# A change to a kernel

A Trainium2 kernel in raw Bass. Each change is traced through the code before it is run; then its result is given, and at the end why.

## The inputs

From the reference program:

~~~python
kernel_name = 'mk_hybrid_d1_jaxref_r8_9e6b59'
~~~

The reference program's inputs, by name, type and shape:

~~~text
L0_attn_a_x: float32 [8, 256, 256]
L0_attn_a_w_qkv: float32 [256, 768]
L0_attn_a_w_out: float32 [256, 256]
L0_attn_a_q_gain: float32 [16]
L0_attn_b_key: float32 [2, 256, 256]
L0_attn_b_value: float32 [2, 256, 256]
L0_attn_b_Wqkv: float32 [768, 256]
L0_attn_b_Wproj: float32 [256, 256]
L0_attn_b_bproj: float32 [256]
L0_ffn_router_w: float32 [256, 64]
L0_ffn_router_bias: float32 [64]
L0_ffn_wg: float32 [64, 256, 64]
L0_ffn_wu: float32 [64, 256, 64]
L0_ffn_wd: float32 [64, 64, 256]
L0_ffn_swg: float32 [2, 256, 256]
L0_ffn_swu: float32 [2, 256, 256]
L0_ffn_swd: float32 [2, 256, 256]
~~~

## The kernel

This version passes the check below. Parts that the changes do not touch are left out, as marked.

~~~python
from contextlib import ExitStack
import numpy as np
import concourse.bass as bass
from concourse import mybir
F32 = mybir.dt.float32
BF16 = mybir.dt.bfloat16
I32 = mybir.dt.int32
U32 = mybir.dt.uint32
ALU = mybir.AluOpType
ACT = mybir.ActivationFunctionType
AX = mybir.AxisListType
P = 128
B, S, D = 8, 256, 256
# ... lines 14 to 18 left out
H, HD = 16, 16
VW = 32
# ... lines 21 to 24 left out
KR = len(TERMS) * HD
# ... lines 26 to 39 left out
        self.sem, self.per_run = sem, per_run
# ... lines 41 to 43 left out
def pipeline(eng, items, depth, unroll, step):
    first = 2 * depth
    loops = (items - first) // unroll
    flags = lambda s: [0 <= s - d < items for d in range(depth + 1)]
    for s in range(first):
        step(s, s % unroll, flags(s))
    with eng.Fori(0, loops) as i:
        for j in range(unroll):
            step(i * unroll + (first + j), (first + j) % unroll, [True] * (depth + 1))
    for s in range(first + loops * unroll, items + depth):
        step(s, s % unroll, flags(s))
def build(nc, t):
    with ExitStack() as ctx:
# ... lines 57 to 131 left out
        vb = [tmp[:, 4096 + 1024 * i:5120 + 1024 * i].rearrange("p (t h w) -> p t h w", t=TB, h=H) for i in range(3)]
# ... lines 133 to 189 left out
        v_done, v_out = signal("v_done", 8), signal("v_out", 8)
# ... lines 191 to 193 left out
        p1_ready, res_ready, p2_ready, p3_ready = (signal(n, 8) for n in ("p1_ready", "res_ready", "p2_ready", "p3_ready"))
        parts_stored = [signal(f"parts_stored{i}", 16 * 8 * B // 2) for i in range(2)]
        stack_in = [signal(f"stack_in{i}", 16 * len(TERMS) * 2 * (3 if i < 2 else 2)) for i in range(3)]
        vb_ready, vpad = signal("vb_ready", 8), signal("vpad", 1)
# ... lines 198 to 200 left out
        neg_out, neg_spread = signal("neg_out", 16), signal("neg_spread", 16)
# ... lines 202 to 215 left out
        sd_done, sx_added = signal("sd_done", 8), signal("sx_added", 8)
# ... lines 217 to 280 left out
        def _(sp):
# ... lines 282 to 301 left out
            for r in range(2):
                def store_parts(b):
                    sp.wait_ge(*p3_ready(r, b + 1))
                    dst = parts[b].rearrange("s q n -> (s q) n").rearrange("(d k h) n -> h d k n", d=HD, h=8)
                    for h8 in range(8):
                        sp.dma_start(dst[h8], pt[b % 2][HD * h8:HD * h8 + HD].rearrange("p s (c n) -> p (s c) n", c=4)
                                     ).then_inc(parts_stored[b % 2].sem, 16)
                def load_stack(b):
                    for side, dst in ((0, qs[b % 3]), (1, ks[b % 3])):
                        for n, term in enumerate(TERMS):
                            src = parts[b].rearrange("s q n -> (s q) n").rearrange("(d k h) n -> k d h n", d=HD, h=H)[term[side] * 2 + side]
                            sp.dma_start(dst[HD * n:HD * n + HD, :, :], src).then_inc(stack_in[b % 3].sem, 16)
                sp.wait_ge(*hot_ready(r, 1))
                for i in range(1, 3):
                    sp.dma_start(ks[i][KR:KM, :, :], ks[0][KR:KM, :, :]).then_inc(hot_ready.sem, 16)
                for b in range(B):
                    store_parts(b)
                    if b == 2:
                        sp.wait_ge(cast_done.sem, 1)
                    if b in (2, 4):
                        sp.wait_ge(*parts_stored[b // 2 - 1](r, 128))
                        load_stack(b // 2 - 1)
                for i in range(2):
                    sp.wait_ge(*parts_stored[i](r, 128 * B // 2))
                for b in range(2, B):
                    if b >= 3:
                        sp.wait_ge(*s2_done(r, (b - 2) * H))
                    load_stack(b)
                    if r == 0:
                        clear_tiles(b)
                if r == 0:
                    clear_tiles(0)
                    clear_tiles(1)
                def load_over(m):
                    i = m % RING
                    pv = sp.value_load(te[0:1, over_pair(m):over_pair(m) + 1], min_val=0, max_val=EMPTY)
                    for half, ev in enumerate((pv & (E - 1), (pv >> 7) & (E - 1))):
                        w = t["we"][bass.ds(ev, 1)].rearrange("e p n -> (e p) n")
                        sp.dma_start(over_gu[i][:, half, :], w[:, 0:4 * FF], cond=(pv & 127) < E).then_inc(over_in[i].sem, 16)
                        sp.dma_start(over_d[i][FF * half:FF * half + FF].rearrange("f (a n) -> f a n", a=2),
                                     w[:, 4 * FF:].rearrange("(a f) n -> f a n", a=2), cond=(pv & 127) < E).then_inc(over_in[i].sem, 16)
                sp.wait_ge(*s2_done(r, B * H))
                if r == 1:
                    sp.wait_ge(op1_done.sem, B)
                if r == 0:
                    sp.wait_ge(op_done.sem, B)
                for g in range(FSLOTS):
                    load_fixed(sp, g)
                if r == 0:
                    for b in range(B):
                        n = NTILE // B
                        sp.dma_start(yd.rearrange("(p a) d -> p a d", a=NTILE)[64:, b * n:b * n + n, :],
                                     zero[64:, :].rearrange("p (a d) -> p a d", a=1).broadcast_to([64, n, D])).then_inc(y_zeroed.sem, 16)
                sp.wait_ge(*te_ready(r, 1))
                for m in range(RING):
                    load_over(m)
                for m in range(RING, FIXED):
                    sp.wait_ge(*ed_done(r, 2 * (m - RING) + 2))
                    load_over(m)
            for i in range(0, NT, TB):
                sp.wait_ge(*g_used(1, (i + TB) * K))
                sp.dma_start(out_tiles[:, i:i + TB, :], X[:, i:i + TB, :]).then_inc(stored.sem, 16)
            sp.wait_ge(stored.sem, 16 * NT // TB)
        @block.gpsimd
        def _(pool):
            pool.memset(mhalf[:, :], -0.5).then_inc(vpad.sem, 1)
            pool.wait_ge(vpad.sem, 1)
            for r in range(2):
                def mark_heads(i):
                    pool.tensor_copy(ks[i][KR:KM, :, :], hot[KR:KM, :].rearrange("p (h o) -> p h o", o=1).broadcast_to([KM - KR, H, S])
                                     ).then_inc(hot_ready.sem, 1)
                def root_quarter(q):
                    tiles = slice(4 * q, 4 * q + 4)
                    pool.wait_ge(*ve_ready(r, q + 1))
                    pool.tensor_tensor(rstd[:, tiles], ve[:, tiles], mhalf[:, tiles], ALU.pow).then_inc(rstd_ready.sem, 1)
                if r == 0:
                    root_quarter(0)
                    root_quarter(1)
                    pool.wait_ge(cload_in.sem, 16 * 7)
                    pool.tensor_copy(cb[:, :], cload).then_inc(cast_done.sem, 1)
                    pool.wait_ge(cast_done.sem, 1)
                    mark_heads(0)
# ... lines 384 to 395 stand in the diff
                    if b >= 3:
                        pool.wait_ge(*pv_done(r, (b - 2) * 4))
# ... lines 398 to 404 stand in the diff
                    tiles, nth = slice(b * TB, b * TB + TB), (4 if r == 0 else 0) + b + 1
                    pool.wait_ge(*ve_ready(r, nth))
                    pool.tensor_tensor(rstd[:, tiles], ve[:, tiles], mhalf[:, tiles], ALU.pow).then_inc(rstd_ready.sem, 1)
                    pool.wait_ge(*rstd_ready(r, nth))
                    for i in range(b * TB, b * TB + TB):
# ... lines 410 to 423 stand in the diff
                        pool.wait_ge(*neg_spread(r, 2 * s + 1))
                        pool.tensor_tensor(xb, xb, bproj[:, :].rearrange("p (a d) -> p a d", a=1).broadcast_to([P, TB, D]),
                                           ALU.add).then_inc(bias_added.sem, 1)
                        pool.wait_ge(bias_added.sem, s + 1)
                    if s == 0:
                        for i in range(2):
                            pool.wait_ge(*parts_stored[i](r, 128 * B // 2))
                    if s >= 2 and r == 0:
                        pool.wait_ge(*neg_spread(r, min(2 * s + 1, 2 * B)))
                        normal_rows(s - 2)
                pool.wait_ge(*neg_spread(r, 2 * B))
                if r == 1:
                    for b in range(B):
                        normal_rows(b)
                pool.wait_ge(zeroed.sem, 16 * B)
                for i in range(NT):
                    if r == 0 and i == TB:
                        normal_rows(B - 1)
                    if i % 4 == 0:
                        pool.wait_ge(*slot_ready(r, i // 4 + 1))
                    for k in range(K):
                        pool.indirect_dma_start(xd[:, :], bass.IndirectOffsetOnAxis(ap=slot[:, i, k:k + 1], axis=0),
                                                xn_all[:, i, :], None).then_inc(scattered.sem, 16)
                def load_rows(s):
                    i = s % XRING
                    if s % 2 == 0:
                        pool.dma_start(xpair[i], rows_of(xd, s)).then_inc(xd_in[i].sem, 16)
                    else:
                        pv = pool.value_load(te[0:1, over_pair(s // 2):over_pair(s // 2) + 1], min_val=0, max_val=EMPTY)
                        pool.dma_start(xpair[i], rows_of(xd, s), cond=(pv & 127) < E).then_inc(xd_in[i].sem, 16)
                def store_over(s):
                    pv = pool.value_load(te[0:1, over_pair(s // 2):over_pair(s // 2) + 1], min_val=0, max_val=EMPTY)
                    pool.wait_ge(*ya_ready(r, s + 1))
                    pool.wait_ge(*yv_ready(r, s + 1))
                    pool.dma_start(rows_of(yd, s), ypair[s % YRING], cond=(pv & 127) < E).then_inc(y_out[s % YRING].sem, 16)
                pool.wait_ge(*te_ready(r, 1))
                pool.wait_ge(*scattered(r, 16 * NT * K))
                pool.wait_ge(y_zeroed.sem, 16 * B)
                for s in range(XRING):
                    load_rows(s)
                for s in range(PAIRS):
                    if s + XRING < PAIRS:
                        pool.wait_ge(*eT_done(r, s + 1))
                        load_rows(s + XRING)
                    if s >= 3 and s % 2 == 0:
                        store_over(s - 3)
                store_over(PAIRS - 3)
                store_over(PAIRS - 1)
                for i in range(YRING):
                    pool.wait_ge(*y_out[i](r, 16 * PAIRS // YRING))
                for b in range(B):
                    for m in range(TB * K):
                        n = b * TB * K + m
                        if n >= GRING:
                            pool.wait_ge(*g_used(r, n - GRING + 1))
                        pool.indirect_dma_start(gring[n % GRING], None, yd[:, :],
                                                bass.IndirectOffsetOnAxis(ap=slot[:, b * TB + m % TB, m // TB:m // TB + 1], axis=0)
                                                ).then_inc(g_in[n % GRING].sem, 16)
        @block.tensor
        def _(pe):
            pe.wait_ge(consts_in.sem, 16 * len(FIRST))
            def late_in(run, b, half):
                pe.wait_ge(*sg_ready(run, 2 * b + half))
                for w, bank in ((swg, ps[4]), (swu, ps[5])):
                    for j in range(2):
                        ch = half * 2 + j
                        for c in range(KC):
                            mm = pe.matmul(bank[:, j * S:(j + 1) * S], w[:, c, ch * P:(ch + 1) * P],
                                           xnt_all[:, c, b * S:b * S + S], start=(c == 0), stop=(c == KC - 1))
                mm.then_inc(gu_done.sem, 1)
            def late_out(run, b):
                pe.wait_ge(*sg_ready(run, 2 * b + 2))
                pe.wait_ge(*sx_added(run, b))
                for tt in range(TB):
                    for ch in range(SC):
                        mm = pe.matmul(ps[6][:, tt * D:(tt + 1) * D], late_g[(b - EARLY) % 2][:, ch, tt * P:(tt + 1) * P],
                                       swd[:, ch, :], start=(ch == 0), stop=(ch == SC - 1))
                mm.then_inc(sd_done.sem, 1)
            for r in range(2):
                if r == 1:
# ... lines 504 to 516 left out
                def project_step(s, i, has):
# ... lines 518 to 557 left out
                    if has[0]:
                        pe.wait_ge(*v_out(r, s))
# ... lines 560 to 575 left out
                else:
# ... lines 577 to 579 left out
                    for b in range(B):
# ... lines 581 to 584 left out
                        if b == 6:
                            pe.wait_ge(*sx_added(0, B))
# ... lines 587 to 592 left out
                def probs(b, h):
                    i = b % 3
                    if h % 8 == 0:
                        pe.wait_ge(*neg_spread(r, b * 2 + h // 8 + 1))
                    if h == 0 and b < 3:
                        pe.wait_ge(*hot_ready(r, 1 if b == 0 else 33))
                    if b == 0 and h == 0:
                        pe.wait_ge(*v_out(r, B))
# ... lines 601 to 609 left out
                def weigh(b, g, kb):
                    if kb == 0:
                        if g == 0:
                            pe.wait_ge(*vb_ready(r, b + 1))
# ... lines 614 to 616 left out
                    for j in range(4):
                        h = 4 * g + j
                        mm = pe.matmul(ps[4][32 * j:32 * j + VW, g % 2 * S + q0:g % 2 * S + S], vb[b % 3][:, kb, h, :],
# ... lines 620 to 686 left out
                for s in range(B + 2):
                    first, second, third = s < B, 1 <= s <= B, s >= 2
                    for h in range(H + 1):
                        if first and h < H and s * H + h >= early_scores:
# ... lines 691 to 707 left out
                        if first and h == 11:
# ... lines 709 to 756 left out
                def shared_out(s):
                    pe.wait_ge(*sg_ready(r, s * 2 + 2))
                    pe.wait_ge(*sx_added(r, s))
# ... lines 760 to 833 left out
        def _(act):
# ... lines 835 to 845 left out
            for r in range(2):
                if r == 1:
                    barrier(act, "act")
                def project_step(s, i, has):
# ... lines 850 to 868 left out
                    if has[0]:
# ... lines 870 to 873 left out
                        copy(v_all[:, bass.ds(s * TB, TB), :, :].rearrange("p t h d -> p (t h d)"), ps[3][:, :]).then_inc(v_out.sem, 1)
# ... lines 875 to 895 left out
                def keep_qk(b):
                    act.wait_ge(*res_ready(r, max(b - 1, 0)))
                    for side in range(2):
                        act.wait_ge(*qk_done(r, b * 2 + side + 1))
                        act.activation(qr[b % 2][:, side * 512:(side + 1) * 512], ps[1 + side][:, :], ACT.Copy,
                                       scale=HD ** -0.5 if side == 0 else 1.0).then_inc(qk_raw.sem, 1)
                    act.wait_ge(*qk_raw(r, b * 2 + 2))
                def keep_v(b):
                    act.wait_ge(*v_done(r, b + 1))
                    copy(v_all[:, b * TB:b * TB + TB, :, :].rearrange("p t h d -> p (t h d)"), ps[3][:, :]).then_inc(v_out.sem, 1)
# ... lines 906 to 929 left out
                def take_maxima(b, q):
                    act.wait_ge(*mT_done(r, b * 2 + q + 1))
                    act.wait_ge(*neg_spread(r, b * 2 + q - 1))
# ... lines 933 to 948 left out
                for s in range(B + 2):
                    first, second, third = s < B, 1 <= s <= B, s >= 2
                    for h in range(H):
# ... lines 952 to 961 left out
                        if first and h == 11:
# ... lines 963 to 1029 left out
        def _(dve):
# ... lines 1031 to 1090 left out
            def split_rest(b):
                dve.wait_ge(*p1_ready(1, b + 1))
                dve.wait_ge(*p2_ready(1, b))
                dve.wait_ge(*p3_ready(1, b))
                dve.tensor_tensor(res, qr[b % 2], pt[b % 2][:, 0, :], ALU.subtract).then_inc(res_ready.sem, 1)
            def split_last(b):
                dve.wait_ge(*p2_ready(1, b + 1))
                dve.tensor_tensor(pt[b % 2][:, 2, :], res, pt[b % 2][:, 1, :], ALU.subtract).then_inc(p3_ready.sem, 1)
# ... lines 1099 to 1107 left out
            def late_add(run, b):
                dve.wait_ge(*sd_done(run, b + 1))
                xb = X[:, b * TB:b * TB + TB, :]
                dve.tensor_tensor(xb, xb, ps[6][:, :].rearrange("p (t d) -> p t d", t=TB), ALU.add).then_inc(sx_added.sem, 1)
                dve.wait_ge(*sx_added(run, b + 1))
            for r in range(2):
# ... lines 1114 to 1126 left out
                def project_step(s, i, has):
# ... lines 1128 to 1159 left out
                    if has[2]:
# ... lines 1161 to 1164 left out
                        dve.wait_ge(*p3_ready(r, n))
# ... lines 1166 to 1169 left out
                        dve.tensor_tensor(part[:, 2, :], res, part[:, 1, :], ALU.subtract).then_inc(p3_ready.sem, 1)
# ... lines 1171 to 1217 left out
                def group(b, g):
# ... lines 1219 to 1223 left out
                    dve.reciprocal(rs3, o4[:, :, :, HD:HD + 1]).then_inc(rs_ready.sem, 1)
# ... lines 1225 to 1227 left out
                    else:
                        y4 = y_all.rearrange("p (b t) d -> p t b d", t=TB)[
                            :, :, (4 * g) % B:(4 * g) % B + 4, b * (2 * HD) + HD * (g // 2):b * (2 * HD) + HD * (g // 2) + HD]
                    dve.tensor_tensor(y4, o4[:, :, :, 0:HD], rs3.broadcast_to([P, TB, 4, HD]), ALU.mult).then_inc(y_ready.sem, 1)
# ... lines 1232 to 1339 left out
                for s in range(B + 2):
                    first, second, third = s < B, 1 <= s <= B, s >= 2
                    for h in range(H):
                        if first:
# ... lines 1344 to 1415 left out
                def add_shared(s):
# ... lines 1417 to 1419 left out
                    dve.tensor_tensor(xb, xb, ps[4][:, :].rearrange("p (t d) -> p t d", t=TB), ALU.add).then_inc(sx_added.sem, 1)
# ... lines 1421 to 1484 left out
def constants():
# ... lines 1486 to 1494 left out
    half = HD // 2
    rotm = np.zeros((P, P), np.float32)
    for m in range(P):
        rotm[m + half if m % HD < half else m - half, m] = -1.0 if m % HD < half else 1.0
# ... lines 1499 to 1503 left out
    headsum[np.arange(P), np.arange(P) // HD] = 1.0
    headsel = np.zeros((P, 2 * KC, P), np.float32)
    for c in range(2 * KC):
        headsel[32 * c + np.arange(P) // HD, c, np.arange(P)] = 1.0
# ... lines 1508 to 1511 left out
def layout(v):
# ... lines 1513 to 1515 left out
    w = g["L0_attn_a_w_qkv"].reshape(D, 3, H, HD)[:, :, EVEN_FIRST, :].reshape(D, 3 * D)
    a["wqk0"], a["wv0"] = chunked(w[:, :2 * D]), chunked(w[:, 2 * D:])
    a["wo0"] = chunked(g["L0_attn_a_w_out"].reshape(H, HD, D)[EVEN_FIRST].reshape(D, D))
    a["gain"] = np.repeat(g["L0_attn_a_q_gain"][EVEN_FIRST], HD).reshape(KC, P).T
    w = g["L0_attn_b_Wqkv"].reshape(H, 3, HD, D).transpose(3, 1, 0, 2).reshape(D, 3 * D)
# ... lines 1521 to 1544 left out
~~~

## The check

Each version is built for the chip and then run in the instruction-level simulator with its race detector on. The run must end, and the outputs must be finite and agree with the reference within bounds. A version can fail by a data race, a semaphore race, a deadlock, NaN or inf, wrong values, a read of memory that it has not written, or a refusal by the build. The simulator fills memory that was never written with NaN and refuses most reads of bytes that still belong to an earlier tile.

## Change 1, to the kernel above

~~~diff
--- before.py
+++ after.py
@@ -384,12 +384,11 @@
                     pool.wait_ge(*hot_ready(r, 1))
                     root_quarter(2)
                     root_quarter(3)
-                pool.wait_ge(*v_out(r, 8))
-                pool.wait_ge(*p3_ready(r, B))
-                for i in range(3):
-                    pool.memset(vb[i][:, :, :, HD:HD + 1], 1.0)
-                    pool.memset(vb[i][:, :, :, HD + 1:VW], 0.0).then_inc(vpad.sem, 1)
-                pool.wait_ge(vpad.sem, 1 + 3 * (r + 1))
+                def pad_values(first, last):
+                    for i in range(first, last):
+                        pool.memset(vb[i][:, :, :, HD:HD + 1], 1.0)
+                        pool.memset(vb[i][:, :, :, HD + 1:VW], 0.0).then_inc(vpad.sem, 1)
+                    pool.wait_ge(vpad.sem, 1 + 3 * r + last)
                 def copy_v(b):
                     if b >= 2:
                         pool.wait_ge(*neg_spread(r, b * 2 - 2))
@@ -398,7 +397,7 @@
                     pool.tensor_copy(vb[b % 3][:, :, :, 0:HD], v_all[:, b * TB:(b + 1) * TB, :, :]).then_inc(vb_ready.sem, 1)
                 def spread_maxima(b, q):
                     pool.wait_ge(*neg_out(r, b * 2 + q + 1))
-                    pool.wait_ge(*vb_ready(r, min(b + 2, B)))
+                    pool.wait_ge(*vb_ready(r, 1 if b == q == 0 and r == 1 else min(b + 2, B)))
                     pool.tensor_copy(qs[b % 3][KR:KM, 8 * q:8 * q + 8, :],
                                      negmax[KR:KM, q:q + 1, :].broadcast_to([KM - KR, 8, S])).then_inc(neg_spread.sem, 1)
                 def normal_rows(b):
@@ -410,14 +409,25 @@
                         pool.tensor_scalar(xn_all[:, i, :], X[:, i, :], mv[:, i, 0:1], rstd[:, i:i + 1],
                                            ALU.subtract, ALU.mult).then_inc(rp_ready.sem, 1)
                     pool.wait_ge(*rp_ready(r, b * TB + TB))
-                copy_v(0)
+                if r == 1:
+                    pool.wait_ge(*sx_added(0, B))
+                    pool.wait_ge(*v_out(r, 1))
+                    pad_values(0, 1)
+                    copy_v(0)
+                    spread_maxima(0, 0)
+                    pool.wait_ge(*neg_spread(r, 1))
+                pool.wait_ge(*v_out(r, 8))
+                pool.wait_ge(*p3_ready(r, B))
+                pad_values(r, 3)
+                if r == 0:
+                    copy_v(0)
                 copy_v(1)
                 for s in range(B + 1):
                     if s >= 1:
                         spread_maxima(s - 1, 1)
                         if s + 1 < B:
                             copy_v(s + 1)
-                    if s < B:
+                    if s < B and (s > 0 or r == 0):
                         spread_maxima(s, 0)
                     if s < B and r == 1:
                         xb = X[:, s * TB:s * TB + TB, :]
~~~

### Trace

1. Hunks, in order.
 - Hunk 1: the pool waits `v_out(r, 8)` and `p3_ready(r, B)` move later. The pad memsets of `vb[0..2]` become `pad_values(first, last)`, ending in a wait on `vpad`.
 - Hunk 2: `spread_maxima` waits for `vb_ready` 1 instead of 2 when b = q = 0 and r = 1. It touches `qs[0][KR:KM, 0:8]`, `negmax` and `neg_spread`.
 - Hunk 3: in run 1 the pool waits `sx_added(0, B)` and `v_out(1, 1)`, pads `vb[0]`, copies V block 0 and spreads the first maxima. Only then does it take the old two waits and pad `vb[1]` and `vb[2]`.
 - Hunk 3, loop: the call `spread_maxima(0, 0)` is skipped in run 1.

2. `vpad` arithmetic. The first memset of `mhalf` gives 1.
 - Run 0: `pad_values(0, 3)` adds 3 and waits 1 + 0 + 3 = 4.
 - Run 1: `pad_values(0, 1)` adds 1, total 5, and waits 1 + 3 + 1 = 5.
 - Run 1: `pad_values(1, 3)` adds 2, total 7, and waits 1 + 3 + 3 = 7.
 
 The removed wait was 1 + 3(r + 1), so 4 and 7. Totals and slots agree: each run pads 0, 1 and 2 once. Only the pool increments this semaphore in the printed lines.

3. Run 0 order. `v_out`, `p3_ready`, three pads, `copy_v(0)`, `copy_v(1)`, then the loop with `s > 0 or r == 0` true. The new conditional in `spread_maxima` yields `min(b + 2, B)` because r = 0. Run 0 is unchanged.

4. Are the maxima of run 1 spread once each? Before the loop (0,0) gives `neg_spread` 1 of the run. At s = 0 nothing is spread. At s = 1 come (0,1), `copy_v(2)` and (1,0), giving 2 and 3. At s = 7 come (6,1) and (7,0), giving 14 and 15. At s = 8 comes (7,1), giving 16. The end wait `neg_spread(r, 2 * B)` asks for 16.

5. `vb_ready` in run 1. `copy_v(0)` gives 1, which is what the early spread now waits for; the old value 2 would have hung, since `copy_v(1)` is issued later. At s = 1, (0,1) waits for 2, already issued by `copy_v(1)`. Then `copy_v(2)` gives 3, and (1,0) waits 3. At s = 7, (7,0) waits `min(9, 8)` = 8, after `copy_v(8 - 1)` issued at s = 6. Every wait is met by an earlier pool instruction.

6. Can the pool hang at `neg_out(1, 1)`, now reached before blocks 1 and 2 are padded? A producer would have to need something the pool issues later: `vb_ready` 2, `vpad` 7, `bias_added` or a later `neg_spread`. In the earlier order the same producer had to finish after only two V copies, with bias addition still ahead. The only new omissions are the pads of `vb[1]`, `vb[2]` and `copy_v(1)`. Printed consumers of those are in `weigh`: `pe.wait_ge(*vb_ready(r, b + 1))`, where b = 1 asks for 2. Block 1 is weighed with probabilities that need `neg_spread(r, b * 2 + h // 8 + 1)`, that is 3, well after 1. ACT's first maxima wait `neg_spread(r, -1)` and its second `neg_spread(r, 0)`, neither needing the new trip. No cycle shows.

7. Can `sx_added(0, B)` or `v_out(1, 1)` hang? PE itself has `pe.wait_ge(*sx_added(0, B))` at b == 6 of the run 1 projection, and the pool formerly waited for all eight `v_out` of run 1, so both events already had to occur with the pool stopped there. `sx_added(0, B)` is 8 with eight increments per run, and later increments only raise it. `v_out(1, 1)` is 8 + 1 = 9, and `keep_v` runs in block order on one strict-FIFO ACT queue, so the first increment of run 1 is block 0.

8. Reads of the new early `copy_v(0)`. It reads `v_all[:, 0:2]`, written by `keep_v(0)` with `.then_inc(v_out.sem, 1)`, attached to the writer itself. Later `keep_v` calls write other tiles of `v_all`. Its destination columns `0:HD` are disjoint from the pads, and the pads are waited anyway. Does `vb[0]` keep run 0 readers? Pool has passed run 0's expert phase, which depends on attention having ended, so `weigh(6)` of run 0 is past.

9. The new write of `qs[0][KR:KM, 0:8]`. `load_stack` fills `HD * n` rows below KR, so the partitions differ. Old readers include run 0's `probs` of block 6, finished before run 1. `negmax` is read after `neg_out(1, 1)`, and ACT may reuse q = 0 only after `neg_spread` 1 (b = 1, q = 0 waits for 1). That reuse is ordered by the increment on the copy.

10. Removed protection: what shares bytes with `vb[0]`, at `tmp[:, 4096:5120]`? The pads and copy no longer follow `p3_ready(1, 8)` or `v_out(1, 8)`. DVE still runs `split_rest` and `split_last` on `res`, `qr` and `pt`. Does `pt` overlap? SP reads `pt` in `store_parts`, and the passing pool wrote all three `vb` slots after `p3_ready` without waiting for `parts_stored`; it takes that wait only at s == 0. So `pt` cannot lie there without a race already. For `res` and `qr` the declarations are left out, so overlap with slot 0 is neither shown nor excluded. Slots 1 and 2 still wait for `p3_ready`.

11. Which earlier user could `sx_added(0, B)` cover? `late_out` reads `late_g[...]` and fills `ps[6]`; `late_add` increments `sx_added` after reading that bank. Hence its eighth increment follows all late reads of `late_g` in run 0, whether or not those tiles lie in `tmp`. Formerly that ordering came indirectly through PE's wait at b == 6 and `v_out(1, 8)`; now it is direct. Placement of `gring` and the other `tmp` views is left out too.

12. Bias addition in run 1, s = 0: it waits `neg_spread(r, 1)`, met by the early spread, then writes X. `v_out(1, 8)` and `p3_ready(1, 8)` still precede it in pool program order. Legality: the same memset, copy and broadcast operands on SBUF appear as before; GpSimd touches no PSUM. No new space.

13. Weighing. Counts, slots and waits all close, and no printed line shows a cycle. The riskiest access is the early write of `vb[0]` while run 1's splitting still goes on. The waits on `sx_added(0, B)` and `v_out(1, 1)` close late shared-expert readers and the V source; overlap with `res` or `qr` would make a data race, but no printed line places them there. A pass is forecast, with a data race as the main alternative.

Verdict before the run: it passes the check (chance of passing: 71 in 100).

### Result

The version passed the check.

## Why change 1 passed

A near version failed with a data race:

~~~text
RaceCondition: Serialization hazard (Pool instruction with Q7 core 0 writing SBUF partitions 96-111 then Pool instruction with Q7 core 6 writing SBUF partitions 96-111): the earlier instruction is Pool instruction #294 and engine Pool is only synchronized with Pool instructions through #293 when the current instruction issues; two Q7 cores both reading, or both writing, the same 16 SBUF partitions at the same time can corrupt data and hang the Pool engine (seen on trn2 hardware). Make the Pool engine wait for the earlier instruction's completion before it issues the current one.
Earlier instruction:
[cut]
~~~

From that version to this one:

~~~diff
--- before.py
+++ after.py
@@ -416,4 +416,5 @@
                     copy_v(0)
                     spread_maxima(0, 0)
+                    pool.wait_ge(*neg_spread(r, 1))
                 pool.wait_ge(*v_out(r, 8))
                 pool.wait_ge(*p3_ready(r, B))
~~~

The change most easily breaks where the early `spread_maxima(0, 0)` in run 1 meets the next Pool writes, the pads of `pad_values(r, 3)`. The spread writes `qs[b % 3][KR:KM, ...]`, so its Q7 cores are counted from KR. The pads and V copies write `vb`, viewed on all partitions from 0. One group of 16 partitions therefore belongs to different cores in the two instructions.

The line that keeps it right is `pool.wait_ge(*neg_spread(r, 1))` after the early spread, which holds the pad of `vb[1]` until the spread has completed. Without it, the waits on `v_out(r, 8)` and `p3_ready(r, B)` stand between them, and neither reports that Pool instruction complete.

The near version differs only in that wait. Its message shows core 0, then core 6, both writing partitions 96-111: likely the spread and the first memset of `vb[1]`. The message states the rule; the Trainium skill's GPSIMD page agrees that consecutive Pool instructions are no barrier between cores.

The other side closes too. Before the spread, `vb_ready(r, 1)` proves `copy_v(0)` complete, and in the loop `copy_v(s + 1)` waits `neg_spread(r, 2s)`, the count left by `spread_maxima(s - 1, 1)`.

On a chip. No chip run of this version is shown, and a pass in the simulator leaves that open.

The trace in hindsight. The forecast was right. 

The trace nevertheless omits the real risk. Steps 1 and 4 list the early spread without its following wait, step 12 treats the bias addition and legality, and step 13 ranks the early write of `vb[0]` as riskiest. Q7 cores with different start partitions are never tested, so the pass was reached without the line that secures it.

Steps 2, 4 and 5 recount correctly: `vpad` 5 then 7, `neg_spread` up to 16, `vb_ready` 1 for the early spread. Steps 8, 10 and 11 lean on left-out lines; the result settles, for the simulator, the doubt about `res` or `qr` overlapping `vb[0]`, and the doubt about a cycle in step 6.

To carry over. When a Pool instruction whose operand starts at a nonzero partition is moved, check that a wait or an explicit drain that covers it stands before the next Pool instruction from another start where the two both read, or both write, those partitions, and that the one before it was covered too.
